# A change to a kernel

A Trainium2 kernel in raw Bass. Each change is traced through the code before it is run; then its result is given, and at the end why.

## The inputs

From the reference program:

~~~python
kernel_name = 'mk_prb_d1_jaxref_r2_206248'
_drawn_inputs = setup_inputs
def setup_inputs(seed: int=0):
    np.random.seed(seed)
    _w = jnp.asarray
    def _L0_attn_setup():
        import jax, jax.numpy as jnp
        import numpy as np
        B, L, E, H = (4, 2048, 512, 16)
        D = E // H
        EPS = 0.0001
        key = jax.random.key(seed)
        k1, k2, k3 = jax.random.split(key, 3)
        x = jax.random.normal(k1, (B, L, E), dtype=jnp.float32)
        W_qkv = jax.random.normal(k2, (E, 3 * E), dtype=jnp.float32) * (1.0 / np.sqrt(E))
        b_qkv = jnp.zeros((3 * E,), dtype=jnp.float32)
        W_out = jax.random.normal(k3, (E, E), dtype=jnp.float32) * (1.0 / np.sqrt(E))
        b_out = jnp.zeros((E,), dtype=jnp.float32)
        return {'x': x, 'W_qkv': W_qkv, 'b_qkv': b_qkv, 'W_out': W_out, 'b_out': b_out}
    _L0_attn_in = _L0_attn_setup()
    def _L0_ffn_setup():
        import jax, jax.numpy as jnp
        import numpy as np
        N_EXPERT_CAPACITY = 2
        key = jax.random.key(seed)
        k1, k2, k3, k4 = jax.random.split(key, 4)
        B, S, D, E, F = (8, 512, 512, 8, 1024)
        x = jax.random.normal(k1, (B, S, D), dtype=jnp.float32)
        choice_w = jax.random.uniform(k2, (E, D), dtype=jnp.float32, minval=-1.0, maxval=1.0) * (1.0 / np.sqrt(D))
        w1 = jax.random.uniform(k3, (E, D, F), dtype=jnp.float32, minval=-1.0, maxval=1.0) * (1.0 / np.sqrt(D))
        w2 = jax.random.uniform(k4, (E, F, D), dtype=jnp.float32, minval=-1.0, maxval=1.0) * (1.0 / np.sqrt(F))
        return {'x': x, 'choice_w': choice_w, 'w1': w1, 'w2': w2}
    _L0_ffn_in = _L0_ffn_setup()
    _d = {'L0_attn_x': _L0_attn_in['x'], 'L0_attn_W_qkv': _L0_attn_in['W_qkv'], 'L0_attn_b_qkv': _L0_attn_in['b_qkv'], 'L0_attn_W_out': _L0_attn_in['W_out'], 'L0_attn_b_out': _L0_attn_in['b_out'], 'L0_ffn_choice_w': _L0_ffn_in['choice_w'], 'L0_ffn_w1': _L0_ffn_in['w1'], 'L0_ffn_w2': _L0_ffn_in['w2']}
    _x0 = _d['L0_attn_x']
    _d['L0_attn_x'] = jax.random.normal(jax.random.fold_in(jax.random.key(seed), 1), (2, 4096, 512), dtype=_x0.dtype)
    del _x0
    return _d
def setup_inputs(seed=0):
    import zlib
    import numpy as np
    out = dict(_drawn_inputs(seed))
    spreads = {'L0_attn_b_qkv': (0.0, 0.1), 'L0_attn_b_out': (0.0, 0.1)}
    factors = {}
    for name, (base, spread) in spreads.items():
        noise = np.random.default_rng([zlib.crc32(name.encode()), seed]).standard_normal(out[name].shape)
        drawn = base * np.exp(spread * noise) if base else spread * noise
        out[name] = jnp.asarray(drawn.astype(out[name].dtype))
    for name, factor in factors.items():
        out[name] = (out[name] * factor).astype(out[name].dtype)
    return out
~~~

## The kernel

This version passes the check below. Parts that the changes do not touch are left out, as marked.

~~~python
from contextlib import ExitStack
import numpy as np
import concourse.bass as bass
from concourse import mybir
ALU = mybir.AluOpType
ACT = mybir.ActivationFunctionType
AX = mybir.AxisListType
F32 = mybir.dt.float32
F32R = mybir.dt.float32r
BF16 = mybir.dt.bfloat16
I32 = mybir.dt.int32
P = 128
B, L, D = 2, 4096, 512
H, HD = 16, 32
E, F = 8, 1024
CAP = L * 2 // E
KD = D // P
G = KD
HPG = P // HD
KF = F // P
BLK = 512
TPB = BLK // P
NBLK = L // BLK
NT = L // P
ROW = D + E
LN_EPS = 1e-5
NORM_EPS = 1e-4
UNITS = B * CAP // BLK
HALVES = CAP // BLK
SLOT_TILES = CAP // P
BITS = 30
VW = P + 2
CON_LOADS = 4 + KD
HALF = D // 2
Q, K, V, O = range(4)
AHEAD, DMA_AHEAD = 1, 16
ROUTE = BITS + 4
C_IDENT, C_BLOCK, C_LOWER, C_IOTA, C_COS, C_SIN, C_EIGHT, C_TILE, C_PCOL, C_HEAD, C_END = np.cumsum(
    [0, P, P, P, P, NT, NT, 8, NT, 1, HPG]).tolist()
def constants():
    p = np.arange(P)
    c = np.zeros((P, C_END), np.float32)
    same = p[:, None] // NT == p[None, :] // NT
    c[:, C_IDENT:C_BLOCK] = np.eye(P)
    c[:, C_BLOCK:C_LOWER] = same
    c[:, C_LOWER:C_IOTA] = same & (p[:, None] < p[None, :])
    c[:, C_IOTA:C_COS] = p[None, :]
    angle = (np.float32(np.pi / 2) * np.arange(L, dtype=np.float32) / np.float32(L)).reshape(NT, P).T
    c[:, C_COS:C_SIN] = np.cos(angle)
# ... lines 50 to 52 left out
    c[:, C_PCOL] = p
    c[:, C_HEAD:C_END] = p[:, None] // HD == np.arange(HPG)[None, :]
    bits = np.zeros((P, NT), np.int32)
    bits[:, :BITS] = 1 << np.arange(BITS - 1, -1, -1)
    return c, bits
class Steps:
    def __init__(self, eng, sem):
        self.eng, self.sem, self.base, self.n, self.outer = eng, sem, 0, 0, []
    def did(self, ins):
        ins.then_inc(self.sem, 1)
        self.n += 1
    def wait(self):
        self.eng.wait_ge(self.sem, self.base + self.n)
    def enter(self, turn, per_turn):
        self.outer.append((self.base, self.n, per_turn))
        self.base, self.n = self.base + self.n + turn * per_turn, 0
    def leave(self, turns):
        base, n, per_turn = self.outer.pop()
        assert self.n == per_turn, f"{self.n} steps in a body of {per_turn}"
        self.base, self.n = base, n + turns * per_turn
def build(nc, x, w_qkv, b_qkv, w_out, b_out, choice_w, w1, w2, consts, bits, out, scratch):
    xf = x.rearrange("b l d -> (b l) d")
    of = out.rearrange("b l d -> (b l) d")
    with ExitStack() as ctx:
        def sem(name):
            return ctx.enter_context(nc.semaphore(name))
        def keep(name, shape, dt=F32):
            return ctx.enter_context(nc.sbuf_tensor(name, shape, dt))
        ps = ctx.enter_context(nc.psum_tensor("ps", [P, 8, 512], F32))
# ... lines 82 to 90 left out
        with ExitStack() as early:
            def sb(name, shape, dt=F32):
                return early.enter_context(nc.sbuf_tensor(name, shape, dt))
# ... lines 94 to 134 left out
        def raw_weights(part):
            return qT[:, part, L // 2:].rearrange("p (k d) -> p k d", k=KD)
        def q_part(pair, par):
            return pair[:, 1, :, :, :].rearrange("p g t c -> p (g t c)")[:, par * D:(par + 1) * D].rearrange(
                "p (g c) -> p g c", g=G)
        with ExitStack() as late:
            def sb(name, shape, dt=F32):
                return late.enter_context(nc.sbuf_tensor(name, shape, dt))
# ... lines 143 to 158 left out
            idx_f = sb("idx_f", [P, 8])
            idx_next = sb("idx_next", [P, B * SLOT_TILES], I32)
            idx = sb("idx", [P, B * SLOT_TILES], I32)
        table_in, con_in = sem("table_in"), sem("con_in")
        w_in = [sem(f"w{part}_in") for part in "qkvo"]
# ... lines 164 to 175 left out
        sums_ready = sem("sums_ready")
        q_hi_ready, q_ready, ctx_done = sem("q_hi_ready"), sem("q_ready"), sem("ctx_done")
        sin_ready, o_raw, o_ready = sem("sin_ready"), sem("o_raw"), sem("o_ready")
        otr_done, oT_hi_ready, oT_ready = sem("otr_done"), sem("oT_hi_ready"), sem("oT_ready")
        out_done, res_ready, fin = sem("out_done"), sem("res_ready"), sem("fin")
        xo_in = [sem(f"xo_in{s}") for s in range(2)]
        out_stored = [sem(f"out_stored{s}") for s in range(2)]
        soft_sub, soft_exp, prob_ready, prob_stored = sem("soft_sub"), sem("soft_exp"), sem("prob_ready"), sem("prob_stored")
        route_dve, route_pe = sem("route_dve"), sem("route_pe")
        rank_out = sem("rank_out")
        w1_in, w2_in = sem("w1_in"), sem("w2_in")
        w1_hi_ready, w1_ready, w2_hi_ready, w2_ready = sem("w1_hi_ready"), sem("w1_ready"), sem("w2_hi_ready"), sem("w2_ready")
        rows_in = [sem(f"rows_in{s}") for s in range(2)]
        list_dve, list_pe, idx_ready, idx_copied = sem("list_dve"), sem("list_pe"), sem("idx_ready"), sem("idx_copied")
        gtr_done, xi_hi_ready, xi_ready = sem("gtr_done"), sem("xi_hi_ready"), sem("xi_ready")
        up_done, silu_done, h_ready = sem("up_done"), sem("silu_done"), sem("h_ready")
        down_done, y_ready = sem("down_done"), sem("y_ready")
        added = [sem(f"added{b}") for b in range(B)]
        block = ctx.enter_context(nc.Block())
        def first(t, n):
            return not isinstance(t, int) or t >= n
        def apart(eng):
            eng.nop(nofuse=True)
        def stage2_steps(eng, step):
            for t in range(2):
                step(t, t % 2)
            with eng.Fori(0, (NT - 4) // 2) as j:
                for s in range(2):
                    step(j * 2 + (2 + s), s)
            for t in range(NT - 2, NT + 2):
                step(t, t % 2)
        @block.sync
        def _(sp):
            for signal in (mm_done, kv_done, vv_ready, q_read, k_read, v_read, lg_read, o_raw, otr_done, out_done, fin, list_pe, idx_ready,
                           silu_done, h_ready, down_done, y_ready):
                sp.sem_inc(signal, AHEAD)
            for signal in (prob_stored, *out_stored):
                sp.sem_inc(signal, DMA_AHEAD)
            def store_normed(j, s):
                sp.wait_ge(xn_ready, j * TPB + (2 * s + 2))
                sp.dma_start(scratch[bass.ds(j * BLK + 2 * s * P, 2 * P), 0:D].rearrange("(t p) d -> p t d", p=P),
                             xn[:, 2 * s:2 * s + 2, :]).then_inc(xn_stored[s], 16)
            def load_x(row):
                sp.dma_start(xq[:, :, :], xf[bass.ds(row, 2 * P), :].rearrange("(t p) d -> p t d", p=P)
                             ).then_inc(x_in, 16)
            def load_weights(part):
                src = w_out if part == O else w_qkv[:, part * D:(part + 1) * D]
                sp.dma_start(raw_weights(part), src.rearrange("(k p) d -> p k d", p=P)).then_inc(w_in[part], 16)
            load_x(0)
            sp.dma_start(xo[:, :, :], xf[2 * P:4 * P, :].rearrange("(t p) d -> p t d", p=P)).then_inc(x_in, 16)
            sp.dma_start(con[:, :], consts).then_inc(table_in, 16)
            sp.dma_start(bit[:, :], bits).then_inc(table_in, 16)
            load_weights(Q)
            load_weights(V)
# ... lines 230 to 242 left out
            def load_w1(e):
                sp.dma_start(w1_raw[:, :, :], w1[bass.ds(e, 1), :, :].rearrange("e (k p) f -> p (e k) f", p=P)
                             ).then_inc(w1_in, 16)
            def load_w2(e):
                sp.dma_start(w2_raw[:, :, :], w2[bass.ds(e, 1), :, :].rearrange("e (k p) d -> p (e k) d", p=P)
                             ).then_inc(w2_in, 16)
            for b in range(B):
# ... lines 250 to 262 left out
                def load_res(t, par):
                    sp.dma_start(xo[:, par, :], xf[bass.ds(b * L + t * P, P), :]).then_inc(xo_in[par], 16)
                for t in range(2):
                    sp.wait_ge(out_stored[t], DMA_AHEAD + b * (NT // 2) * 16)
                    load_res(t, t)
                sp.wait_ge(prob_ready, b + 1)
                sp.dma_start(scratch[bass.ds(b * L, L), D:ROW].rearrange("(t p) e -> p t e", p=P),
                             prob[:, :, :]).then_inc(prob_stored, 16)
                def store_out(t, par):
                    sp.wait_ge(fin, AHEAD + b * NT + t + 1)
                    sp.dma_start(of[bass.ds(b * L + t * P, P), :], xo[:, par, :]).then_inc(out_stored[par], 16)
                with sp.Fori(0, NT // 2 - 1) as j:
                    for par in range(2):
                        store_out(j * 2 + par, par)
                        sp.wait_ge(out_stored[par], DMA_AHEAD + (b * (NT // 2) + j + 1) * 16)
                        load_res(j * 2 + (2 + par), par)
                for par in range(2):
                    store_out(NT - 2 + par, par)
            with sp.Fori(0, E) as e:
                nxt_e = (e + 1) % E
                sp.wait_ge(w1_ready, (e + 1) * KF)
                load_w1(nxt_e)
                sp.wait_ge(w2_ready, (e + 1) * KF)
                load_w2(nxt_e)
            sp.wait_ge(w1_in, 16 * (E + 1))
            sp.wait_ge(w2_in, 16 * (E + 1))
            for s in range(2):
                sp.wait_ge(xn_stored[s], 16 * (B * NBLK + 1))
                sp.wait_ge(out_stored[s], DMA_AHEAD + 16 * B * NT // 2)
            sp.wait_ge(prob_stored, DMA_AHEAD + 16 * B)
            for b in range(B):
                sp.wait_ge(added[b], 16 * E * SLOT_TILES)
        @block.gpsimd
        def _(pool):
            pool.wait_ge(w_hi_ready, 4)
            nc.gpsimd.tensor_tensor(wo_lo[:, :, :], raw_weights(O), wo_hi[:, :, :].bitcast(F32), ALU.subtract
                                    ).then_inc(wo_ready, 1)
            pool.wait_ge(con_in, CON_LOADS * 16)
            with pool.Fori(0, B) as b:
                with pool.Fori(0, NT // 2) as j:
                    for par in range(2):
                        n = b * NT + j * 2 + par
                        pool.wait_ge(xo_in[par], (b * (NT // 2) + j + 1) * 16)
                        nc.gpsimd.tensor_tensor(xo[:, par, :], xo[:, par, :], bo[:, :], ALU.add).then_inc(res_ready, 1)
            def gather(table, col, buf, tt):
                nc.gpsimd.indirect_dma_start(rows[:, buf, tt, :], None, scratch[:, :],
                                             bass.IndirectOffsetOnAxis(ap=table[:, col:col + 1], axis=0)
                                             ).then_inc(rows_in[buf], 16)
            def copy_list():
                nc.gpsimd.tensor_copy(idx[:, :], idx_next[:, :]).then_inc(idx_copied, 1)
            for s in range(2):
                pool.wait_ge(xn_stored[s], 16 * (B * NBLK + 1))
                pool.wait_ge(out_stored[s], DMA_AHEAD + 16 * B * NT // 2)
            pool.wait_ge(prob_stored, DMA_AHEAD + 16 * B)
            pool.wait_ge(idx_ready, AHEAD + 1)
            for tt in range(TPB):
                gather(idx_next, tt, 0, tt)
            pool.wait_ge(idx_ready, AHEAD + B)
            copy_list()
            with pool.Fori(0, E) as e:
                for u in range(UNITS):
                    b = u // HALVES
                    pool.wait_ge(y_ready, AHEAD + e * (UNITS * TPB) + u * TPB)
                    if u == UNITS - 1:
                        pool.wait_ge(idx_ready, AHEAD + e * B + 2 * B)
                    elif u == 0:
                        pool.wait_ge(idx_copied, e + 1)
                    apart(pool)
                    for tt in range(TPB):
                        if u == UNITS - 1:
                            gather(idx_next, tt, 0, tt)
                        else:
                            gather(idx, (u + 1) * TPB + tt, (u + 1) % 2, tt)
                    for tt in range(TPB):
                        pool.wait_ge(y_ready, AHEAD + e * (UNITS * TPB) + (u * TPB + tt + 1))
                        apart(pool)
                        nc.gpsimd.indirect_dma_start(
                            of[:, :], bass.IndirectOffsetOnAxis(ap=idx[:, u * TPB + tt:u * TPB + tt + 1], axis=0),
                            y[:, tt, :], None, compute_op=ALU.add).then_inc(added[b], 16)
                for b in range(B):
                    pool.wait_ge(added[b], (e + 1) * (16 * SLOT_TILES))
                pool.wait_ge(rows_in[0], e * (64 * UNITS // 2) + 64 * (UNITS // 2 + 1))
                apart(pool)
                copy_list()
            pool.wait_ge(rows_in[0], 64 * (E * UNITS // 2 + 1))
        @block.scalar
        def _(act):
            def sqrt(j, s):
                act.wait_ge(var_ready, j * 2 + s + 1)
                nc.scalar.activation(std[:, :], var1[:, :], ACT.Sqrt).then_inc(std_ready, 1)
            def turned_hi(j, t, matmuls, bank=7):
                act.wait_ge(tr_done, j * TPB + t + 1)
                if matmuls is not None:
                    act.wait_ge(mm_done, AHEAD + matmuls)
                nc.scalar.copy(xT_hi[:, :, t * P:(t + 1) * P],
                               ps[:, bank, :].rearrange("p (k c) -> p k c", k=KD)).then_inc(xT_hi_ready, 1)
            sqrt(0, 0)
            sqrt(0, 1)
            for part in (Q, V, K):
                act.wait_ge(w_in[part], 16)
                if part == V:
# ... lines 364 to 366 left out
                if part == Q:
                    for t in range(TPB):
                        turned_hi(0, t, None, 4 + t)
            act.wait_ge(w_in[O], 16)
            nc.scalar.copy(wo_hi[:, :, :], raw_weights(O)).then_inc(w_hi_ready, 1)
# ... lines 372 to 374 left out
                    def q_out(m):
                        act.wait_ge(mm_done, AHEAD + n * 12 + (m + 1))
                        nc.scalar.activation(qT[:, m, bass.ds(i * BLK, BLK)], ps[:, (5, 6, 5, 4)[m], :], ACT.Relu,
                                             bias=bq[:, m:m + 1]).then_inc(q_read, 1)
# ... lines 379 to 389 left out
                def q_hi(t, par):
                    if first(t, 2):
                        act.wait_ge(ctx_done, b * NT + t - 1)
                    nc.scalar.copy(q_part(vv_hi, par), qT[:, :, bass.ds(t * P, P)]).then_inc(q_hi_ready, 1)
# ... lines 394 to 411 left out
            def w1_high(e, m):
                sl = slice(m * P, (m + 1) * P)
                nc.scalar.copy(w1_hi[:, :, sl], w1_raw[:, :, sl]).then_inc(w1_hi_ready, 1)
            def rows_hi(unit, tt):
                act.wait_ge(gtr_done, unit * TPB + tt + 1)
                nc.scalar.copy(xi_hi[:, :, tt * P:(tt + 1) * P],
                               ps[:, 6 + tt % 2, :].rearrange("p (k c) -> p k c", k=KD)).then_inc(xi_hi_ready, 1)
            act.wait_ge(w1_in, 16)
            for m in range(KF):
                w1_high(0, m)
            for tt in range(TPB):
                rows_hi(0, tt)
            with act.Fori(0, E) as e:
                for u in range(UNITS):
                    n = e * UNITS + u
                    for m in range(KF):
                        act.wait_ge(up_done, n * KF + m + 1)
                        act.wait_ge(h_ready, AHEAD + n * KF + max(m - 1, 0))
                        nc.scalar.activation(hf[:, m % 2, :], ps[:, m % 2, :], ACT.Silu).then_inc(silu_done, 1)
                        if u == 0:
                            if m == 0:
                                act.wait_ge(w2_in, (e + 1) * 16)
                                act.wait_ge(down_done, AHEAD + n * TPB)
                            nc.scalar.copy(w2_hi[:, m, :], w2_raw[:, m, :]).then_inc(w2_hi_ready, 1)
                    if u == 0:
                        act.wait_ge(idx_copied, e + 1)
                    else:
                        before = u - 1
                        act.wait_ge(added[before // HALVES],
                                    (e * SLOT_TILES + (before % HALVES + 1) * TPB) * 16)
                    for tt in range(TPB):
                        rows_hi(n + 1, tt)
                        act.wait_ge(down_done, AHEAD + n * TPB + tt + 1)
                        apart(act)
                        nc.scalar.activation(y[:, tt, :], ps[:, 2 + tt % 2, :], ACT.Copy,
                                             scale=rows[:, u % 2, tt, bass.ds(D + e, 1)]).then_inc(y_ready, 1)
                        if u == UNITS - 1:
                            if tt == 0:
                                act.wait_ge(w1_in, e * 16 + 32)
                            for m in (2 * tt, 2 * tt + 1):
                                w1_high(e, m)
        @block.vector
        def _(dve):
            me = Steps(dve, dve_steps)
            def norm_half(j, s, src, loads, reuse):
                dve.wait_ge(x_in, loads * 16)
                for tt in range(2):
                    me.did(nc.vector.bn_stats(stats[:, tt, :], src[:, tt, :]))
                me.wait()
                apart(dve)
                for tt in range(2):
                    me.did(nc.vector.bn_aggr(mv[:, tt, :], stats[:, tt, :]))
                me.wait()
                nc.vector.tensor_scalar(var1[:, :], mv[:, :, 1], LN_EPS, None, ALU.add).then_inc(var_ready, 1)
                dve.wait_ge(std_ready, j * 2 + s + 1)
                me.did(nc.vector.reciprocal(rstd[:, :], std[:, :]))
# ... lines 468 to 482 left out
            def turned_lo(j, t, bank=7):
                dve.wait_ge(xT_hi_ready, j * TPB + t + 1)
                sl = slice(t * P, (t + 1) * P)
                nc.vector.tensor_tensor(xT_lo[:, :, sl], ps[:, bank, :].rearrange("p (k c) -> p k c", k=KD),
                                        xT_hi[:, :, sl].bitcast(F32), ALU.subtract).then_inc(xT_ready, 1)
# ... lines 488 to 506 left out
            N_BLOCK, N_PAIR, N_BATCH, N_EXPERT = 2 * 9 + 2 * TPB, 10, 389, 40
            with dve.Fori(0, B) as b:
# ... lines 509 to 511 left out
                me.wait()
                apart(dve)
                with dve.Fori(0, NBLK) as i:
                    me.enter(i, N_BLOCK)
# ... lines 516 to 518 left out
                    for t in range(TPB):
# ... lines 520 to 529 left out
                        for trig, c in ((0, C_COS), (1, C_SIN)):
                            me.did(nc.vector.tensor_scalar(vv_hi[:, par, :, trig, 0:VW], v,
                                                           con[:, bass.ds(c + i * TPB + t, 1)], None, ALU.mult))
                        me.wait()
                        for trig, c in ((0, C_COS), (1, C_SIN)):
# ... lines 535 to 545 left out
                def softmax_start():
                    me.did(nc.vector.tensor_reduce(top[:, :], logit[:, :, :], AX.X, ALU.max))
                    me.wait()
                    nc.vector.tensor_tensor(logit[:, :, :], logit[:, :, :],
                                            top[:, :].rearrange("p (t e) -> p t e", e=1).to_broadcast([P, NT, E]),
                                            ALU.subtract).then_inc(soft_sub, 1)
                def softmax_end():
# ... lines 553 to 556 left out
                    me.wait()
                    dve.wait_ge(prob_stored, DMA_AHEAD + b * 16)
                    nc.vector.tensor_tensor(prob[:, :, :], logit[:, :, :],
                                            top[:, :].rearrange("p (t e) -> p t e", e=1).to_broadcast([P, NT, E]),
# ... lines 561 to 579 left out
                def q_lo(t, par):
                    dve.wait_ge(q_hi_ready, b * NT + t + 1)
                    nc.vector.tensor_tensor(q_part(vv_lo, par), qT[:, :, bass.ds(t * P, P)],
                                            q_part(vv_hi, par).bitcast(F32), ALU.subtract).then_inc(q_ready, 1)
                q_lo(0, 0)
                softmax_end()
                def search_start():
                    dve.wait_ge(route_pe, b * ROUTE + 1)
                    me.did(nc.vector.tensor_copy(probT[:, :, :].rearrange("p h c -> p (h c)"), ps[:, 7, 0:2 * P]))
                    me.did(nc.vector.memset(thr[:, :], 0))
                    me.wait()
                def count(s):
                    me.did(nc.vector.tensor_tensor(cand[:, :], thr[:, :], bit[:, bass.ds(s, 1)].to_broadcast([P, 2]),
                                                   ALU.bitwise_or))
                    me.wait()
                    for h in range(2):
                        last = nc.vector.tensor_scalar(mark[:, h, :], probT[:, h, :], cand[:, h:h + 1].bitcast(F32),
                                                       None, ALU.is_ge, ALU.add, accum_out=cnt[:, h:h + 1])
                    last.then_inc(route_dve, 1)
                def settle(s):
                    dve.wait_ge(route_pe, b * ROUTE + s + 2)
                    me.did(nc.vector.tensor_scalar(hit[:, :], ps[:, 7, 0:2], float(CAP) - 0.5, None, ALU.is_ge))
                    me.wait()
                    apart(dve)
                    me.did(nc.vector.copy_predicated(thr[:, :], hit[:, :], cand[:, :]))
                    me.wait()
                above, equal = logit[:, :, :].rearrange("p t e -> p (t e)"), probE[:, :, :].rearrange("p e t -> p (e t)")
                above, equal = (a.rearrange("p (h c) -> p h c", h=2) for a in (above, equal))
                def rank_marks():
                    for h in range(2):
                        t_h = thr[:, h:h + 1].bitcast(F32)
                        me.did(nc.vector.tensor_scalar(above[:, h, :], probT[:, h, :], t_h, None, ALU.is_gt, ALU.add,
                                                       accum_out=cnt[:, h:h + 1]))
                        last = nc.vector.tensor_scalar(equal[:, h, :], probT[:, h, :], t_h, None, ALU.is_equal, ALU.add,
                                                       accum_out=cnt[:, 2 + h:3 + h])
                    last.then_inc(route_dve, 1)
# ... lines 616 to 631 left out
                def rank_number():
                    dve.wait_ge(route_pe, b * ROUTE + BITS + 3)
                    me.did(nc.vector.tensor_copy(pre[:, 2:4], ps[:, 7, 0:2]))
                    me.wait()
                    for h in range(2):
                        me.did(nc.vector.tensor_tensor_scan(mark[:, h, :], above[:, h, :], above[:, h, :],
                                                            pre[:, 2 + h:3 + h], ALU.add, ALU.max))
                    me.wait()
                    me.did(nc.vector.tensor_tensor(mark[:, :, :], mark[:, :, :], above, ALU.mult))
                    me.wait()
                    nc.vector.tensor_scalar(mark[:, :, :], mark[:, :, :], -1.0, None, ALU.add).then_inc(route_dve, 1)
                def rank_split():
                    dve.wait_ge(route_pe, b * ROUTE + BITS + 4)
                    rank_i = probT[:, :, :].rearrange("p h c -> p (h c)").bitcast(I32)
                    part_i = mark[:, :, :].rearrange("p h c -> p (h c)").bitcast(I32)
                    nc.vector.tensor_copy(rank_i, ps[:, 7, 0:2 * P]).then_inc(rank_out, 1)
                    dve.wait_ge(rank_out, b + 1)
                    for op, by, dst in ((ALU.bitwise_and, P - 1, rank_lo), (ALU.arith_shift_right, 7, rank_hi)):
                        me.did(nc.vector.tensor_scalar(part_i, rank_i, by, None, op))
                        me.wait()
                        me.did(nc.vector.tensor_copy(dst[:, bass.ds(b, 1), 0:E, :].rearrange("p b e t -> p (b e t)"),
                                                     part_i))
                        me.wait()
                def step(t, par):
# ... lines 656 to 661 left out
                    if not isinstance(t, int) or t < NT:
# ... lines 663 to 668 left out
                        dve.wait_ge(o_raw, AHEAD + b * NT + t + 1)
                        me.did(nc.vector.tensor_scalar(rden[:, :, :], o[:, :, P:P + HPG], NORM_EPS, None, ALU.add))
                        me.wait()
                        me.did(nc.vector.reciprocal(rden[:, :, :], rden[:, :, :]))
# ... lines 673 to 694 left out
                def dve_steps2():
                    for t in range(2):
                        step(t, t % 2)
                    with dve.Fori(0, (NT - 4) // 2) as j:
                        me.enter(j, N_PAIR)
                        for s in range(2):
                            step(j * 2 + (2 + s), s)
                        me.leave((NT - 4) // 2)
                    for t in range(NT - 2, NT + 2):
                        step(t, t % 2)
                dve_steps2()
                rank_split()
                me.leave(B)
            def list_head(e, b, turn):
                r = rank_hi[:, b, bass.ds(e, 1), :].rearrange("p e t -> p t e").to_broadcast([P, NT, 8])
                me.did(nc.vector.tensor_tensor(
                    one_hi[:, :, :], r,
                    con[:, C_EIGHT:C_TILE].rearrange("p (a c) -> p a c", a=1).to_broadcast([P, NT, 8]), ALU.is_equal))
                me.wait()
                dve.wait_ge(list_pe, AHEAD + turn * 4)
                me.did(nc.vector.tensor_tensor(
                    pay[:, :, 0:8], one_hi[:, :, :],
                    con[:, C_TILE:C_PCOL].rearrange("p (t a) -> p t a", a=1).to_broadcast([P, NT, 8]), ALU.mult))
                me.did(nc.vector.tensor_scalar(pay[:, :, 8:16], one_hi[:, :, :], con[:, C_PCOL:C_HEAD], None,
                                               ALU.mult))
            def list_part(e, b, turn, c):
                if c >= 2:
                    dve.wait_ge(list_pe, AHEAD + turn * 4 + c - 1)
                r = rank_lo[:, b, bass.ds(e, 1), c * 8:(c + 1) * 8].rearrange("p e t -> p t e").to_broadcast([P, 8, P])
                nc.vector.tensor_tensor(
                    one_lo[:, c % 2, :, :], r,
                    iota_bf[:, :].rearrange("p (a c) -> p a c", a=1).to_broadcast([P, 8, P]), ALU.is_equal
                ).then_inc(list_dve, 1)
            def list_tail(b, turn, copies):
                dve.wait_ge(list_pe, AHEAD + turn * 4 + 4)
                me.did(nc.vector.tensor_scalar(idx_f[:, :], ps[:, 4, 0:8], float(P), float(b * L), ALU.mult, ALU.add))
                me.wait()
                if copies is not None:
                    dve.wait_ge(idx_copied, copies)
                nc.vector.tensor_tensor(idx_next[:, b * SLOT_TILES:(b + 1) * SLOT_TILES], ps[:, 4, 8:16], idx_f[:, :],
                                        ALU.add).then_inc(idx_ready, 1)
            def w1_low(m, ready):
                dve.wait_ge(w1_hi_ready, ready)
                sl = slice(m * P, (m + 1) * P)
                nc.vector.tensor_tensor(w1_lo[:, :, sl], w1_raw[:, :, sl], w1_hi[:, :, sl].bitcast(F32),
                                        ALU.subtract).then_inc(w1_ready, 1)
            def rows_lo(unit, tt):
                dve.wait_ge(xi_hi_ready, unit * TPB + tt + 1)
                sl = slice(tt * P, (tt + 1) * P)
                nc.vector.tensor_tensor(xi_lo[:, :, sl], ps[:, 6 + tt % 2, :].rearrange("p (k c) -> p k c", k=KD),
                                        xi_hi[:, :, sl].bitcast(F32), ALU.subtract).then_inc(xi_ready, 1)
            for s in range(2):
                dve.wait_ge(out_stored[s], DMA_AHEAD + 16 * B * NT // 2)
                dve.wait_ge(xn_stored[s], 16 * (B * NBLK + 1))
            for b in range(B):
                list_head(0, b, b)
                for c in range(4):
                    list_part(0, b, b, c)
                list_tail(b, b, None)
            for m in range(2):
                w1_low(m, m + 1)
            for tt in range(TPB):
                rows_lo(0, tt)
            for m in range(2, KF):
                w1_low(m, m + 1)
            with dve.Fori(0, E) as e:
                me.enter(e, N_EXPERT)
                for u in range(UNITS):
                    n = e * UNITS + u
                    for m in range(KF):
                        dve.wait_ge(silu_done, AHEAD + n * KF + m + 1)
                        if m == 0:
                            dve.wait_ge(down_done, AHEAD + n * TPB)
                        me.did(nc.vector.tensor_copy(h_hi[:, m, :], hf[:, m % 2, :]))
                        me.wait()
                        nc.vector.tensor_tensor(h_lo[:, m, :], hf[:, m % 2, :], h_hi[:, m, :].bitcast(F32),
                                                ALU.subtract).then_inc(h_ready, 1)
                        if u == 0:
                            dve.wait_ge(w2_hi_ready, e * KF + m + 1)
                            nc.vector.tensor_tensor(w2_lo[:, m, :], w2_raw[:, m, :], w2_hi[:, m, :].bitcast(F32),
                                                    ALU.subtract).then_inc(w2_ready, 1)
                    turn = e * B + (B + u)
                    if u < B:
                        list_head(e + 1, u, turn)
                    for tt in range(TPB):
                        rows_lo(n + 1, tt)
                        if u < B:
                            list_part(e + 1, u, turn, tt)
                        if u == UNITS - 1:
                            for m in (2 * tt, 2 * tt + 1):
                                w1_low(m, e * KF + (KF + m + 1))
                    if u < B:
                        list_tail(u, turn, e + 1)
                me.leave(E)
        @block.tensor
        def _(pe):
            def product(dst, lhs, rhs, start, stop):
                (a_hi, a_lo), (b_hi, b_lo) = lhs, rhs
                nc.tensor.matmul(dst, a_hi, b_hi, start=start, stop=False, skip_group_check=True)
                nc.tensor.matmul(dst, a_hi, b_lo, start=False, stop=False, skip_group_check=True)
                return nc.tensor.matmul(dst, a_lo, b_hi, start=False, stop=stop, skip_group_check=True)
            def pair(ab, *where):
                return tuple(a[where] for a in ab)
            xT, wq, wo = (xT_hi, xT_lo), (wq_hi, wq_lo), (wo_hi, wo_lo)
            al = slice(None)
            def turn_x(j, t, bank=7):
                pe.wait_ge(xn_ready, j * TPB + (t + 1))
                if bank == 7 and not isinstance(j, int):
                    pe.wait_ge(xT_ready, j * TPB + t)
                for k in range(KD):
                    last = nc.tensor.transpose(ps[:, bank, k * P:(k + 1) * P], xn[:, t, k * P:(k + 1) * P], ident)
                last.then_inc(tr_done, 1)
# ... lines 807 to 811 left out
            with pe.Fori(0, B) as b:
# ... lines 813 to 815 left out
                def q_first(half):
                    cols = slice(half * HALF, (half + 1) * HALF)
                    for k in range(KD):
                        last = product(ps[:, 5, cols], pair(wq, al, k, slice(0, P)), pair(xT, al, k, cols),
                                       k == 0, k == KD - 1)
                    if half == 1:
                        last.then_inc(mm_done, 1)
                q_first(0)
                with pe.Fori(0, NBLK) as i:
                    n = b * NBLK + i
                    def kv(t):
                        par = t % 2
                        pe.wait_ge(k_ready, n * TPB + t + 1)
                        pe.wait_ge(vv_ready, AHEAD + n * TPB + t + 1)
                        for g in range(G):
                            cols = slice(g * P, (g + 1) * P)
                            last = product(ps[:, g, 0:2 * VW].rearrange("p (a c) -> p a c", a=2),
                                           pair((k_hi, k_lo), al, par, cols),
                                           pair((vv_hi, vv_lo), al, par, g, al, slice(0, VW)), False, False)
                        last.then_inc(kv_done, 1)
                    pe.wait_ge(xT_ready, (n + 1) * TPB)
                    q_first(1)
                    for m in range(1, KD):
                        if m == 1:
                            pe.wait_ge(lg_read, AHEAD + n * TPB)
                        elif m == 2:
                            pe.wait_ge(q_read, AHEAD + n * KD + 1)
                        else:
                            pe.wait_ge(k_read, AHEAD + n * TPB)
                        for k in range(KD):
                            last = product(ps[:, (5, 6, 5, 4)[m], :], pair(wq, al, k, slice(m * P, (m + 1) * P)),
                                           pair(xT, al, k, al), k == 0, k == KD - 1)
                        last.then_inc(mm_done, 1)
                    for t in range(TPB):
                        tok = slice(t * P, (t + 1) * P)
                        if t == 0:
                            pe.wait_ge(w_ready, 2)
                            pe.wait_ge(q_read, AHEAD + n * KD + 3)
                        else:
                            pe.wait_ge(v_read, AHEAD + n * TPB + t)
                            pe.wait_ge(lg_read, AHEAD + n * TPB + t)
                        for bank, cols in ((5, slice(2 * D, 2 * D + HALF)), (6, slice(2 * D + HALF, 3 * D + E))):
                            for k in range(KD):
                                last = product(ps[:, bank, 0:cols.stop - cols.start], pair(xT, al, k, tok),
                                               pair(wq, al, k, cols), k == 0, k == KD - 1)
                        last.then_inc(mm_done, 1)
                        if t in (0, TPB - 1):
                            turn_x(n + 1, t)
                        if t == 0:
                            pe.wait_ge(w_ready, 3)
                            pe.wait_ge(wo_ready, 1)
                            pe.wait_ge(q_read, AHEAD + n * KD + 4)
                        else:
                            pe.wait_ge(k_read, AHEAD + n * TPB + t)
                        for k in range(KD):
                            last = product(ps[:, 4, :], pair(xT, al, k, tok), pair(wq, al, k, slice(D, 2 * D)),
                                           k == 0, k == KD - 1)
                        last.then_inc(mm_done, 1)
# ... lines 874 to 881 left out
                def exchange(k):
                    pe.wait_ge(route_dve, b * ROUTE + k + 1)
                def step(t, par):
# ... lines 885 to 908 left out
                    if first(t, 2):
                        pe.wait_ge(oT_ready, b * NT + t - 1)
                        pe.wait_ge(fin, AHEAD + b * NT + t - 2)
                        for k in range(KD):
                            last = product(ps[:, 4 + par, :], pair((k_hi, k_lo), al, par, slice(k * P, (k + 1) * P)),
                                           pair(wo, al, k, al), k == 0, k == KD - 1)
                        last.then_inc(out_done, 1)
# ... lines 916 to 933 left out
                pe.wait_ge(rank_out, b + 1)
            def make_list(turn, c):
                if c == 0:
                    pe.wait_ge(idx_ready, AHEAD + turn)
                pe.wait_ge(list_dve, turn * 4 + (c + 1))
                for j in range(8):
                    last = nc.tensor.matmul(ps[:, 4, 0:16], one_lo[:, c % 2, j, :], pay[:, c * 8 + j, :],
                                            start=(c == 0 and j == 0), stop=(c == 3 and j == 7),
                                            skip_group_check=True)
                last.then_inc(list_pe, 1)
            def turn_rows(buf, loaded, before, tt):
                pe.wait_ge(rows_in[buf], loaded)
                if before is not None:
                    pe.wait_ge(xi_ready, before)
                for k in range(KD):
                    last = nc.tensor.transpose(ps[:, 6 + tt % 2, k * P:(k + 1) * P],
                                               rows[:, buf, tt, k * P:(k + 1) * P], ident)
                last.then_inc(gtr_done, 1)
            for b in range(B):
                for c in range(4):
                    make_list(b, c)
            for tt in range(TPB):
                turn_rows(0, 64, tt - 1 if tt >= 2 else None, tt)
            xi, w1s, w2s, hs = (xi_hi, xi_lo), (w1_hi, w1_lo), (w2_hi, w2_lo), (h_hi, h_lo)
            with pe.Fori(0, E) as e:
                for u in range(UNITS):
                    n = e * UNITS + u
                    pe.wait_ge(xi_ready, (n + 1) * TPB)
                    for m in range(KF):
                        if u == 0:
                            pe.wait_ge(w1_ready, e * KF + (m + 1))
                        pe.wait_ge(silu_done, AHEAD + n * KF + max(m - 1, 0))
                        for k in range(KD):
                            last = product(ps[:, m % 2, :], pair(w1s, al, k, slice(m * P, (m + 1) * P)),
                                           pair(xi, al, k, al), k == 0, k == KD - 1)
                        last.then_inc(up_done, 1)
                    for tt in range(TPB):
                        turn_rows((u + 1) % 2, e * 128 + ((u + 1) // 2 + 1) * 64, (n + 1) * TPB + (tt - 1), tt)
                        pe.wait_ge(y_ready, AHEAD + n * TPB + max(tt - 1, 0))
                        for k in range(KF):
                            if tt == 0:
                                pe.wait_ge(h_ready, AHEAD + n * KF + (k + 1))
                                if u == 0:
                                    pe.wait_ge(w2_ready, e * KF + (k + 1))
                            last = product(ps[:, 2 + tt % 2, :], pair(hs, al, k, slice(tt * P, (tt + 1) * P)),
                                           pair(w2s, al, k, al), k == 0, k == KF - 1)
                        last.then_inc(down_done, 1)
                        if u < B:
                            make_list(e * B + (B + u), tt)
_INS = ['L0_attn_x', 'L0_attn_W_qkv', 'L0_attn_b_qkv', 'L0_attn_W_out', 'L0_attn_b_out', 'L0_ffn_choice_w',
        'L0_ffn_w1', 'L0_ffn_w2']
def kernel(**inputs):
    import concourse.bacc as bacc
    from concourse.bass_utils import run_bass_kernel_spmd as run
    nc = bacc.Bacc("TRN2", target_bir_lowering=False, num_devices=1)
    arrays, args = {}, []
    table, bits = constants()
    for name, a in [(n, np.ascontiguousarray(inputs[n])) for n in _INS] + [("consts", table), ("bits", bits)]:
        arrays[f"in_{name}_dram"] = a
        args.append(nc.dram_tensor(f"in_{name}_dram", a.shape, mybir.dt.from_np(a.dtype), kind="ExternalInput").ap())
    args.append(nc.dram_tensor("out_0_dram", (B, L, D), F32, kind="ExternalOutput").ap())
    args.append(nc.dram_tensor("normed_rows", (B * L, ROW), F32, kind="Internal").ap())
    build(nc, *args)
    r = run(nc, [arrays], core_ids=[0])
    return r.results[0]["out_0_dram"]
~~~

## The check

Each version is built for the chip and then run in the instruction-level simulator with its race detector on. The run must end, and the outputs must be finite and agree with the reference within bounds. A version can fail by a data race, a semaphore race, a deadlock, NaN or inf, wrong values, a read of memory that it has not written, or a refusal by the build. The simulator fills memory that was never written with NaN and refuses most reads of bytes that still belong to an earlier tile.

## Change 1, to the kernel above

~~~diff
--- before.py
+++ after.py
@@ -209,7 +209,7 @@
             for signal in (mm_done, kv_done, vv_ready, q_read, k_read, v_read, lg_read, o_raw, otr_done, out_done, fin, list_pe, idx_ready,
                            silu_done, h_ready, down_done, y_ready):
                 sp.sem_inc(signal, AHEAD)
-            for signal in (prob_stored, *out_stored):
+            for signal in (prob_stored, *out_stored, *added):
                 sp.sem_inc(signal, DMA_AHEAD)
             def store_normed(j, s):
                 sp.wait_ge(xn_ready, j * TPB + (2 * s + 2))
@@ -291,7 +291,7 @@
                 sp.wait_ge(out_stored[s], DMA_AHEAD + 16 * B * NT // 2)
             sp.wait_ge(prob_stored, DMA_AHEAD + 16 * B)
             for b in range(B):
-                sp.wait_ge(added[b], 16 * E * SLOT_TILES)
+                sp.wait_ge(added[b], DMA_AHEAD + 16 * E * SLOT_TILES)
         @block.gpsimd
         def _(pool):
             pool.wait_ge(w_hi_ready, 4)
@@ -308,42 +308,43 @@
                 nc.gpsimd.indirect_dma_start(rows[:, buf, tt, :], None, scratch[:, :],
                                              bass.IndirectOffsetOnAxis(ap=table[:, col:col + 1], axis=0)
                                              ).then_inc(rows_in[buf], 16)
-            def copy_list():
-                nc.gpsimd.tensor_copy(idx[:, :], idx_next[:, :]).then_inc(idx_copied, 1)
+            def copy_list(b):
+                cols = slice(b * SLOT_TILES, (b + 1) * SLOT_TILES)
+                nc.gpsimd.tensor_copy(idx[:, cols], idx_next[:, cols]).then_inc(idx_copied, 1)
             for s in range(2):
                 pool.wait_ge(xn_stored[s], 16 * (B * NBLK + 1))
                 pool.wait_ge(out_stored[s], DMA_AHEAD + 16 * B * NT // 2)
             pool.wait_ge(prob_stored, DMA_AHEAD + 16 * B)
             pool.wait_ge(idx_ready, AHEAD + 1)
+            copy_list(0)
             for tt in range(TPB):
                 gather(idx_next, tt, 0, tt)
-            pool.wait_ge(idx_ready, AHEAD + B)
-            copy_list()
             with pool.Fori(0, E) as e:
                 for u in range(UNITS):
                     b = u // HALVES
                     pool.wait_ge(y_ready, AHEAD + e * (UNITS * TPB) + u * TPB)
-                    if u == UNITS - 1:
-                        pool.wait_ge(idx_ready, AHEAD + e * B + 2 * B)
-                    elif u == 0:
-                        pool.wait_ge(idx_copied, e + 1)
+                    if u == 1:
+                        pool.wait_ge(idx_ready, AHEAD + e * B + 2)
+                        apart(pool)
+                        copy_list(1)
+                    elif u == UNITS - 1:
+                        pool.wait_ge(idx_ready, AHEAD + e * B + 3)
+                        pool.wait_ge(added[0], DMA_AHEAD + (e + 1) * (16 * SLOT_TILES))
+                        pool.wait_ge(rows_in[1], e * (64 * UNITS // 2) + 64)
+                        apart(pool)
+                        copy_list(0)
                     apart(pool)
                     for tt in range(TPB):
-                        if u == UNITS - 1:
-                            gather(idx_next, tt, 0, tt)
-                        else:
-                            gather(idx, (u + 1) * TPB + tt, (u + 1) % 2, tt)
+                        col = ((u + 1) % UNITS) * TPB + tt
+                        gather(idx_next, col, (u + 1) % 2, tt)
                     for tt in range(TPB):
                         pool.wait_ge(y_ready, AHEAD + e * (UNITS * TPB) + (u * TPB + tt + 1))
                         apart(pool)
                         nc.gpsimd.indirect_dma_start(
                             of[:, :], bass.IndirectOffsetOnAxis(ap=idx[:, u * TPB + tt:u * TPB + tt + 1], axis=0),
                             y[:, tt, :], None, compute_op=ALU.add).then_inc(added[b], 16)
-                for b in range(B):
-                    pool.wait_ge(added[b], (e + 1) * (16 * SLOT_TILES))
-                pool.wait_ge(rows_in[0], e * (64 * UNITS // 2) + 64 * (UNITS // 2 + 1))
+                pool.wait_ge(added[1], DMA_AHEAD + (e + 1) * (16 * SLOT_TILES))
                 apart(pool)
-                copy_list()
             pool.wait_ge(rows_in[0], 64 * (E * UNITS // 2 + 1))
         @block.scalar
         def _(act):
@@ -434,11 +435,11 @@
                                 act.wait_ge(down_done, AHEAD + n * TPB)
                             nc.scalar.copy(w2_hi[:, m, :], w2_raw[:, m, :]).then_inc(w2_hi_ready, 1)
                     if u == 0:
-                        act.wait_ge(idx_copied, e + 1)
+                        act.wait_ge(added[B - 1], DMA_AHEAD + e * (SLOT_TILES * 16))
                     else:
                         before = u - 1
                         act.wait_ge(added[before // HALVES],
-                                    (e * SLOT_TILES + (before % HALVES + 1) * TPB) * 16)
+                                    DMA_AHEAD + (e * SLOT_TILES + (before % HALVES + 1) * TPB) * 16)
                     for tt in range(TPB):
                         rows_hi(n + 1, tt)
                         act.wait_ge(down_done, AHEAD + n * TPB + tt + 1)
@@ -746,11 +747,10 @@
             for s in range(2):
                 dve.wait_ge(out_stored[s], DMA_AHEAD + 16 * B * NT // 2)
                 dve.wait_ge(xn_stored[s], 16 * (B * NBLK + 1))
-            for b in range(B):
-                list_head(0, b, b)
-                for c in range(4):
-                    list_part(0, b, b, c)
-                list_tail(b, b, None)
+            list_head(0, 0, 0)
+            for c in range(4):
+                list_part(0, 0, 0, c)
+            list_tail(0, 0, None)
             for m in range(2):
                 w1_low(m, m + 1)
             for tt in range(TPB):
@@ -773,18 +773,19 @@
                             dve.wait_ge(w2_hi_ready, e * KF + m + 1)
                             nc.vector.tensor_tensor(w2_lo[:, m, :], w2_raw[:, m, :], w2_hi[:, m, :].bitcast(F32),
                                                     ALU.subtract).then_inc(w2_ready, 1)
-                    turn = e * B + (B + u)
-                    if u < B:
-                        list_head(e + 1, u, turn)
+                    made, of_b, turn = u % HALVES == 0, (u // HALVES + 1) % B, e * B + (u // HALVES + 1)
+                    of_e = e + 1 if of_b == 0 else e
+                    if made:
+                        list_head(of_e, of_b, turn)
                     for tt in range(TPB):
                         rows_lo(n + 1, tt)
-                        if u < B:
-                            list_part(e + 1, u, turn, tt)
+                        if made:
+                            list_part(of_e, of_b, turn, tt)
                         if u == UNITS - 1:
                             for m in (2 * tt, 2 * tt + 1):
                                 w1_low(m, e * KF + (KF + m + 1))
-                    if u < B:
-                        list_tail(u, turn, e + 1)
+                    if made:
+                        list_tail(of_b, turn, e * B + 1)
                 me.leave(E)
         @block.tensor
         def _(pe):
@@ -949,9 +950,8 @@
                     last = nc.tensor.transpose(ps[:, 6 + tt % 2, k * P:(k + 1) * P],
                                                rows[:, buf, tt, k * P:(k + 1) * P], ident)
                 last.then_inc(gtr_done, 1)
-            for b in range(B):
-                for c in range(4):
-                    make_list(b, c)
+            for c in range(4):
+                make_list(0, c)
             for tt in range(TPB):
                 turn_rows(0, 64, tt - 1 if tt >= 2 else None, tt)
             xi, w1s, w2s, hs = (xi_hi, xi_lo), (w1_hi, w1_lo), (w2_hi, w2_lo), (h_hi, h_lo)
@@ -978,8 +978,8 @@
                             last = product(ps[:, 2 + tt % 2, :], pair(hs, al, k, slice(tt * P, (tt + 1) * P)),
                                            pair(w2s, al, k, al), k == 0, k == KF - 1)
                         last.then_inc(down_done, 1)
-                        if u < B:
-                            make_list(e * B + (B + u), tt)
+                        if u % HALVES == 0:
+                            make_list(e * B + (u // HALVES + 1), tt)
 _INS = ['L0_attn_x', 'L0_attn_W_qkv', 'L0_attn_b_qkv', 'L0_attn_W_out', 'L0_attn_b_out', 'L0_ffn_choice_w',
         'L0_ffn_w1', 'L0_ffn_w2']
 def kernel(**inputs):
~~~

### Trace

1. The hunks, in order.
 - SP seeds `added[0]` and `added[1]` by `DMA_AHEAD`, and its last wait on them rises by 16.
 - Pool: `copy_list(b)` copies 8 of 16 columns. It runs once before the loop (b=0), then at u=1 (b=1) and u=3 (b=0). Every gather reads `idx_next`. The waits on `idx_copied` and the end wait on `added[0]` go, and `rows_in[1]` is waited on at u=3.
 - ACT: the u=0 wait moves from `idx_copied` to `added[B - 1]`, and the others gain the seed.
 - DVE and PE: one list in the prologue, then one at u=0 (batch 1 of expert e) and one at u=2 (batch 0 of expert e+1). `list_pe`, `list_dve`, `idx_ready`, `idx_copied` and PSUM bank 4 are involved.

2. Numbers: CAP=1024, UNITS=4, HALVES=2, SLOT_TILES=8, TPB=4. DVE turns: u=0 gives `of_b`=1, `of_e`=e, turn 2e+1; u=2 gives `of_b`=0, `of_e`=e+1, turn 2e+2. For e=0 that is 1 and 2, for e=3 7 and 8, for e=7 15 and 16. PE's `e * B + (u // HALVES + 1)` gives the same turns, after prologue turn 0. No gap or repeat.

3. Does the step count still match `N_EXPERT` = 40? There are 32 `h_hi` copies plus two lists of 3+1 steps, so 40. At e=7, `of_e`=8 reads row E of the ranks for b=0; the old code also read that row. Its allocation and fill are left out, and the access is not new.

4. Are bank 4 and the payload protected? `make_list` at c=0 waits `idx_ready >= 1+turn`, which is the previous tail. `list_head` waits `list_pe >= 1+4*turn`, which is all matmuls of the previous turn. The tail waits for `turn * 4 + 4` more. Bank 4 has the same users as before, so this closes.

5. Who writes `idx_next` before each gather? After the prologue tail `idx_ready` is 2, and Pool waited for 2, so columns 0..7 of expert 0 exist. At u=0 the gathers read 4..7. At u=1 the wait is 1+2e+2=2e+3, reached by the tail of turn 2e+1, so columns 8..11 are ready, and later 12..15 for u=2. At u=3 the wait is 2e+4, the tail of turn 2e+2, and columns 0..3 belong to expert e+1. For e=7 the waits are 17 and 18, and the total is 1+17=18. All are reachable.

6. Can a tail overwrite `idx_next` under a reader? Values of `idx_copied`: 1 after the prologue, 2e+2 after u=1, 2e+3 after u=3. Both tails wait for 2e+1.
 - The u=0 tail writes 8..15. The copy of those columns was count 2e, and the gathers of 12..15 were seen by PE's `rows_in[1] >= e*128+128` in the previous expert, then by ACT and by DVE's `rows_lo`.
 - The u=2 tail writes 0..7. Its copy was count 2e+1, and the gather of 4..7 was confirmed through `rows_lo` at u=0.
 Both overwrites are closed.

7. Are the `rows_in` counts right? Buffer 0 has 64 from the prologue, then 128e+128 at u=1 and 128e+192 at u=3. Buffer 1 has 128e+64 and 128e+128. These match `turn_rows`. Pool's new wait for 128e+64 at u=3 could look like one that the u=2 gathers also fill. However, those were issued after unit 1's `y_ready`, which needs the rows of the first group. The value had been reached before the second group existed.

8. Output and y ordering: scatters of units 0 and 1 add 128 to `added[0]`. At u=3 Pool waits 16+128(e+1), before expert e+1 touches batch 0 and before `copy_list(0)` overwrites `idx[0:8]`. `added[1]` is waited on at the end of the body, before the next `copy_list(1)`. ACT at u=0 waits 16+128e on `added[1]`, so the unit-3 scatters have read `y`. At u=1, 2 and 3 the thresholds are 16+128e+64 and 16+128e+128 on batch 0, then 16+128e+64 on batch 1. The seed precedes every Pool increment through the stores SP issues later. Nothing is open here.

9. Can the new waits form a cycle? Pool u=1 needs the DVE tail of u=0, which needs PE's four `make_list` parts of u=0 and a copy of the previous expert. Pool u=3 needs the u=2 tail, likewise behind it. ACT u=0 needs scatters issued in the previous trip. No cycle.

10. Who orders the writes of `idx` before the scatters that read it? The writer is `nc.gpsimd.tensor_copy(idx[:, cols], idx_next[:, cols]).then_inc(idx_copied, 1)`. The reader is `bass.IndirectOffsetOnAxis(ap=idx[:, u * TPB + tt:u * TPB + tt + 1], axis=0)` in Pool's scatter. The old code had `pool.wait_ge(idx_copied, e + 1)` at u=0, ahead of all scatters. The new Pool block has no wait on `idx_copied`.

11. Does another semaphore carry it? For e=0, u=0 the prologue copy (count 1) fills `idx[0:8]`. The scatter waits on `y_ready` values 2..5. ACT's producer of `y` now waits on `added[1] >= 16`, which SP's seed meets, instead of on `idx_copied`. Only DVE's tail sees count 1, and it comes after the `rows_lo` calls of u=0. Unit 0's `y` does not depend on it. Nothing connects the copy's completion to the first scatter.

12. A middle trip, e=3: `copy_list(1)` at u=1 raises the count to 8. The u=2 scatters read `idx[8:12]`, and the DVE tail of that trip asks only for 7. Count 9 is first asked for at u=0 of e=4, after the u=2 and u=3 scatters. At e=7 count 16 is never asked for. In contrast, the u=1 scatters are covered for batch 0, since the wait `idx_ready >= 2e+3` follows a tail that waited for 2e+1.

13. Does queue order or `apart(pool)` help? `apart` is a sequencer nop and no completion signal. The Trainium skill's "GPSIMD Engine Reference" says consecutive Pool instructions are no barrier between the Q7 cores, and that a reader of partitions another core wrote needs a wait on the producer's semaphore. The copy spreads over eight cores, 16 partitions each. By "DMA: Bandwidth & Descriptors" two Q7 cores generate the descriptors, and here they need offsets from all 128 partitions. The gathers in between read `idx_next` and wait for no copy. This access pair is unordered.

14. Weighing: counts, lists, PSUM and row buffers hold. The fault is the write of `idx` by `copy_list` against the scatter's offset read, first at e=0, u=0 and again at u=2 of each expert. On a likely schedule the values would be right, since the copy is short and `y` arrives late, so wrong numbers rank below a race report. The remaining doubt is whether the detector takes Pool's order from a compute instruction to an indirect DMA as enough. The expected result is a data race on `idx`.

Verdict before the run: it fails with a data race (chance of passing: 24 in 100).

### Result

The version failed with a data race.

~~~text
RaceCondition: Single-core race (core 0)
READ(idx) without proper synchronization with prior op WRITE(idx) which is Pool instruction #71, but this READ is only synchronized with Pool instructions through #70.
Prior Instruction I-390 :  PL TensorCopy wait:S[idx_ready]>=2 out=[dt.int32@idx_set:[[16, 128], [1, 8]]] in=[dt.int32@idx_next_set:[[16, 128], [1, 8]]]  update:S[idx_copied]++1
Current Instruction I-432 :  PL DMACopy out=[dt.float32@out_0_dram_set:[[512, 8192], [1, 512]]] in=[dt.float32@y_set:[[2048, 128], [1, 512]], dt.int32@idx_set:[[16, 128], [1, 1]], R[Pool_last_index_430]] queue=qPoolDynamic mode=Copy oob_is_err=True cce_op=AluOpType.add single_packet=False ant_dge_precooked=False  update:S[added0]+=16
~~~

## Trying a fix

Steps 10 to 12 found this: I-390 is the prologue `copy_list(0)`, Pool #71, and I-432 the first scatter of unit 0, ordered only through #70. Pool must wait for `idx_copied` 2e+1 before unit 0's scatters and, for the same slip, 2e+2 before unit 2's.

~~~diff
--- before.py
+++ after.py
@@ -338,4 +338,6 @@
                         col = ((u + 1) % UNITS) * TPB + tt
                         gather(idx_next, col, (u + 1) % 2, tt)
+                    if u % HALVES == 0:
+                        pool.wait_ge(idx_copied, e * B + (u // HALVES + 1))
                     for tt in range(TPB):
                         pool.wait_ge(y_ready, AHEAD + e * (UNITS * TPB) + (u * TPB + tt + 1))
~~~

The waits ask for 1 and 2 at e=0 and for 15 and 16 at e=7; each copy stands earlier in Pool's order, so no cycle arises. The next increment always comes after the wait, and units 1 and 3 inherit the order. The remaining risk is a second race hidden so far, perhaps on `idx_next` or a semaphore, but the recounted overwrites and thresholds hold, so a pass is likely. Chance of passing: 86 in 100.

The patched version stopped with an error in the simulator.

~~~text
RuntimeError: Attempt to update semaphore #173 added0 in software dma but it must start at 0 and instead its value is 16
~~~

### A second try, on top of the first

The first fault no longer shows, and another stops the run: a software-DMA semaphore must start at 0, but semaphore #173, `added0`, holds 16. Change 1 set this off by adding `*added` to the tuple that SP raises by `DMA_AHEAD`; `added[b]` is raised by Pool's indirect DMAs. `added[1]` has the same slip. The `out_stored` seeds differ, since SP's DMAs raise those. A repair must remove the seed and take 16 off every threshold. ACT's u=0 wait would then ask for 0 at e=0. Moved to the end of the trip, it asks for 128(e+1), always positive, and still keeps unit 3's scatters of `y` ahead of the next expert's writes. Those scatters need only unit 3's `y` and earlier lists, so they can finish.

~~~diff
--- before.py
+++ after.py
@@ -210,5 +210,5 @@
                            silu_done, h_ready, down_done, y_ready):
                 sp.sem_inc(signal, AHEAD)
-            for signal in (prob_stored, *out_stored, *added):
+            for signal in (prob_stored, *out_stored):
                 sp.sem_inc(signal, DMA_AHEAD)
             def store_normed(j, s):
@@ -292,5 +292,5 @@
             sp.wait_ge(prob_stored, DMA_AHEAD + 16 * B)
             for b in range(B):
-                sp.wait_ge(added[b], DMA_AHEAD + 16 * E * SLOT_TILES)
+                sp.wait_ge(added[b], 16 * E * SLOT_TILES)
         @block.gpsimd
         def _(pool):
@@ -330,5 +330,5 @@
                     elif u == UNITS - 1:
                         pool.wait_ge(idx_ready, AHEAD + e * B + 3)
-                        pool.wait_ge(added[0], DMA_AHEAD + (e + 1) * (16 * SLOT_TILES))
+                        pool.wait_ge(added[0], (e + 1) * (16 * SLOT_TILES))
                         pool.wait_ge(rows_in[1], e * (64 * UNITS // 2) + 64)
                         apart(pool)
@@ -346,5 +346,5 @@
                             of[:, :], bass.IndirectOffsetOnAxis(ap=idx[:, u * TPB + tt:u * TPB + tt + 1], axis=0),
                             y[:, tt, :], None, compute_op=ALU.add).then_inc(added[b], 16)
-                pool.wait_ge(added[1], DMA_AHEAD + (e + 1) * (16 * SLOT_TILES))
+                pool.wait_ge(added[1], (e + 1) * (16 * SLOT_TILES))
                 apart(pool)
             pool.wait_ge(rows_in[0], 64 * (E * UNITS // 2 + 1))
@@ -437,10 +437,8 @@
                                 act.wait_ge(down_done, AHEAD + n * TPB)
                             nc.scalar.copy(w2_hi[:, m, :], w2_raw[:, m, :]).then_inc(w2_hi_ready, 1)
-                    if u == 0:
-                        act.wait_ge(added[B - 1], DMA_AHEAD + e * (SLOT_TILES * 16))
-                    else:
+                    if u > 0:
                         before = u - 1
                         act.wait_ge(added[before // HALVES],
-                                    DMA_AHEAD + (e * SLOT_TILES + (before % HALVES + 1) * TPB) * 16)
+                                    (e * SLOT_TILES + (before % HALVES + 1) * TPB) * 16)
                     for tt in range(TPB):
                         rows_hi(n + 1, tt)
@@ -454,4 +452,5 @@
                             for m in (2 * tt, 2 * tt + 1):
                                 w1_high(e, m)
+                act.wait_ge(added[B - 1], (e + 1) * (16 * SLOT_TILES))
         @block.vector
         def _(dve):
~~~

Both `added` semaphores now start at 0, and all waits on them ask for positive multiples of 64. Each batch gains 128 per expert, 1024 in all, which SP's final wait matches. ACT's moved wait closes no cycle: Pool's unit 3 needs the list tail of u=2 and `y` already written. The first error ended the run early, perhaps before the `idx` scatters ran, so a hidden race on `idx` or `idx_next` stays the main risk, though the recount finds none. Chance of passing: 86 in 100.

The patched version passed the check.

The pass confirms both repairs together; the run with the waits on `idx_copied` alone no longer showed the first fault but was stopped by the seed of `added0`, and the patched version was not run on a chip. The faults are cured, with more order than needed: ACT's silus of the next expert now also wait for unit 3's scatters. "Those scatters need only unit 3's `y` and earlier lists" is false: Pool also waits there for `added[0]` and `rows_in[1]`.

## Why change 1 failed

An indirect DMA that reads its offsets from a table needs a wait that covers the completion of the copy that wrote it, or an explicit drain, also when both are Pool instructions. The passing kernel had `pool.wait_ge(idx_copied, e + 1)` at u=0, and ACT's wait on the same count held back `y`; change 1 deleted both.

Whether a chip is exposed too is not shown here: the Trainium skill's GPSIMD page says consecutive Pool instructions are no barrier between Q7 cores, while cores 0 and 1 build the descriptors from offsets that all eight cores wrote. Stale offsets would scatter `y` to wrong rows; this was not run.

The second fault has its own rule: the skill's DMA page asks for a semaphore that is 0 at first DMA use, and the simulator enforces it for software DMA. Before the change `added` had no seed.

The trace in hindsight. The forecast of a data race on `idx` was right, and for the right cause. Steps 10 and 11 decided it, and step 12's counts hold for e=3 and e=7. Step 14's open doubt is settled by the race message: Pool order from a compute write to an indirect DMA's offset read does not count.

Step 8 ends with "Nothing is open here", which the second message refutes: it looked at the order of the seed of `added` and not at whether a software DMA may raise a seeded semaphore. Its thresholds still hold in the patched version, less the 16, except that ACT's wait at u=0 now stands at the end of the trip before. Step 14 leaves out u=0 of the later experts, which is open in the same way: count 2e+1 is first asked for by the DVE tail of that same unit, and unit 0's `y` does not depend on it. Step 3 leans on the left-out allocation and fill of the ranks, which lie outside both faults.

To carry over. When a change to a Pool kernel drops a wait on the semaphore of a Pool copy, look for another wait that carries that copy's count to each later Pool indirect DMA that takes its offsets from the copied table; program order and a `nop` do not. When a change seeds a semaphore, look at which DMAs raise it: one that a software DMA raises must start at 0.
